# A change to a kernel

A Trainium2 kernel in raw Bass. Each change is traced through the code before it is run; then its result is given, and at the end why.

## The inputs

From the reference program:

~~~python
kernel_name = 'mk_adaln_ffn_d1_seqx_r4_045ed9'
_drawn_inputs = setup_inputs
def setup_inputs(seed: int=0):
    np.random.seed(seed)
    _w = jnp.asarray
    def _rec_inputs():
        import jax
        import jax.numpy as jnp
        _rk = jax.random.key(seed)
        x = -1.394e-06 + 0.9999 * jax.random.normal(jax.random.fold_in(_rk, 1), (64, 64, 512), jnp.float32)
        _lenS = 64 - jax.random.randint(jax.random.fold_in(_rk, 7), (64,), 0, max(1, 64 // 4) + 1, jnp.int32)
        _lenS2 = 64 - jax.random.randint(jax.random.fold_in(_rk, 8), (64,), 0, max(1, 64 // 4) + 1, jnp.int32)
        cond_2048 = -0.00499425 + 1.0058 * jax.random.normal(jax.random.fold_in(_rk, 11), (64, 512), jnp.float32)
        return (x, cond_2048)
    x, cond_2048 = _rec_inputs()
    def _L0_cond_setup():
        import jax, jax.numpy as jnp
        import numpy as np
        B, T, D = (16, 128, 512)
        key = jax.random.key(seed)
        k0, k1, k2, k3 = jax.random.split(key, 4)
        scale = 1.0 / np.sqrt(D)
        return {'initial_state': jax.random.normal(k0, (B, D), jnp.float32), 'inputs': jax.random.normal(k1, (B, T, D), jnp.float32), 'W_ih': jax.random.normal(k2, (D, 3 * D), jnp.float32) * scale, 'W_hh': jax.random.normal(k3, (D, 3 * D), jnp.float32) * scale, 'b_ih': jnp.zeros((3 * D,), jnp.float32), 'b_hh': jnp.zeros((3 * D,), jnp.float32)}
    _L0_cond_all = _L0_cond_setup()
    _L0_cond_in = {k: v for k, v in _L0_cond_all.items() if k in ('W_ih', 'W_hh', 'b_ih', 'b_hh')}
    del _L0_cond_all
    def _L0_ffn_setup():
        import jax, jax.numpy as jnp
        import numpy as np
        EPS = 1e-07
        def per_token_quant_int8(x, eps=EPS):
            absmax = jnp.max(jnp.abs(x), axis=-1, keepdims=True)
            scale = jnp.maximum(absmax, eps) / 127.0
            q = jnp.clip(jnp.round(x / scale), -128, 127).astype(jnp.int8)
            return (q, scale)
        key = jax.random.key(seed)
        k1, k2, k3, k4 = jax.random.split(key, 4)
        B, S, IN, OUT = (4, 1024, 512, 512)
        x = jax.random.normal(k1, (B, S, IN), dtype=jnp.float32)
        weight = jax.random.randint(k2, (OUT, IN), -127, 128, dtype=jnp.int32).astype(jnp.int8)
        w_scale = jax.random.uniform(k3, (OUT, 1), dtype=jnp.float32) * 0.01 + 0.0001
        bias = jax.random.normal(k4, (OUT,), dtype=jnp.float32)
        return {'x': x, 'weight': weight, 'w_scale': w_scale, 'bias': bias}
    _L0_ffn_all = _L0_ffn_setup()
    _L0_ffn_in = {k: v for k, v in _L0_ffn_all.items() if k in ('weight', 'w_scale', 'bias')}
    del _L0_ffn_all
    return {'x': x, 'cond_2048': cond_2048, 'L0_cond_W_ih': _L0_cond_in['W_ih'], 'L0_cond_W_hh': _L0_cond_in['W_hh'], 'L0_cond_b_ih': _L0_cond_in['b_ih'], 'L0_cond_b_hh': _L0_cond_in['b_hh'], 'L0_ffn_weight': _L0_ffn_in['weight'], 'L0_ffn_w_scale': _L0_ffn_in['w_scale'], 'L0_ffn_bias': _L0_ffn_in['bias']}
def setup_inputs(seed=0):
    import zlib
    import numpy as np
    out = dict(_drawn_inputs(seed))
    spreads = {'L0_cond_b_ih': (0.0, 0.1), 'L0_cond_b_hh': (0.0, 0.1)}
    factors = {}
    for name, (base, spread) in spreads.items():
        noise = np.random.default_rng([zlib.crc32(name.encode()), seed]).standard_normal(out[name].shape)
        drawn = base * np.exp(spread * noise) if base else spread * noise
        out[name] = jnp.asarray(drawn.astype(out[name].dtype))
    for name, factor in factors.items():
        out[name] = (out[name] * factor).astype(out[name].dtype)
    return out
~~~

## The kernel

This version passes the check below. Parts that the changes do not touch are left out, as marked.

~~~python
from contextlib import ExitStack
import concourse.bass as bass
from concourse import mybir
def gru_int8_kernel(nc, x_cols, x, h0, W_ih, W_hh_rz, W_hh_n, biases, weight_t, w_scale, ffn_bias, out):
    F32, F32R = mybir.dt.float32, mybir.dt.float32r
    BF16, F16 = mybir.dt.bfloat16, mybir.dt.float16
    I8, I32 = mybir.dt.int8, mybir.dt.int32
    ALU, ACT = mybir.AluOpType, mybir.ActivationFunctionType
    AXIS_X = mybir.AxisListType.X
    B, T, D = x.shape
    P = 128
    K = D // P
    HALF = D // 2
    G = 3 * D
    RZ = 2 * HALF
    PAIRS = T // 2
    BODY = 4
    TRIPS = T // BODY
    FILL = 2
    W_LAST = TRIPS - 3
    PLAIN = 2
    PIECES = [(k, i) for k in range(K) for i in range(3)]
    RING = BODY
    N0 = 2 * RZ
    EPS, QMAX = 1e-7, 127.0
    MAGIC = 1.5 * 2.0 ** 23
    ctx = ExitStack()
    with ctx:
        def sb(name, shape, dt=F32):
            return ctx.enter_context(nc.sbuf_tensor(name, shape, dt))
        def bank(name):
            return ctx.enter_context(nc.psum_tensor(name, [P, 512], F32))
        def sem(name):
            return ctx.enter_context(nc.semaphore(name))
# ... lines 35 to 41 left out
        bias_all = sb("bias_all", [P, 4 * HALF])
# ... lines 43 to 69 left out
        x_raw = sb("x_raw", [P, 2, K, P])
# ... lines 71 to 73 left out
        bias_rows = gi[0:2, 1].rearrange("p t c -> p (t c)")
# ... lines 75 to 96 left out
        tail_ffn16 = sb("tail_ffn16", [P, 2, HALF], F16)
        ps_rz, ps_n, ps_hT = bank("ps_rz"), bank("ps_n"), bank("ps_hT")
        ps_gi = [bank("ps_gi_rz0"), bank("ps_gi_rz1"), bank("ps_gi_n")]
        ps_gi_d, ps_ffn = bank("ps_gi_d"), bank("ps_ffn")
        inv_cols = ps_hT[:, 2 * P:3 * P]
        def gi_bank(p, i):
            if isinstance(p, int) and p == 1 and i < 2:
                return (ps_ffn, ps_gi_d)[i]
            return ps_gi[i]
        gate = ps_n[:, HALF:]
        wih_loaded = [sem(f"wih_loaded{piece}") for piece in range(len(PIECES))]
        whh_rz_loaded = [sem(f"whh_rz_loaded{i}") for i in range(K)]
        whh_n_loaded = [sem(f"whh_n_loaded{j}") for j in range(2)]
        biases_loaded, h0_loaded = sem("biases_loaded"), sem("h0_loaded")
        ffn_consts_loaded, w8_loaded = sem("ffn_consts_loaded"), sem("w8_loaded")
        zeroed, ident_ready = sem("zeroed"), sem("ident_ready")
        warm_ready, x0_lo_ready = sem("warm_ready"), sem("x0_lo_ready")
        ones_ready = sem("ones_ready")
        biases_ready, ffn_w_ready = sem("biases_ready"), sem("ffn_w_ready")
        biases_spread, table_ready = sem("biases_spread"), sem("table_ready")
        wih_hi_ready, wih_lo_ready = sem("wih_hi_ready"), sem("wih_lo_ready")
        x_loaded = [sem("x_loaded0"), sem("x_loaded1")]
        x0_loaded = [sem("x0_loaded0"), sem("x0_loaded1")]
        x0_hi_ready = sem("x0_hi_ready")
        x_hi_ready, x_lo_ready = sem("x_hi_ready"), sem("x_lo_ready")
        gi_done = [sem(f"gi_done{i}") for i in range(3)]
        gi_used = [sem(f"gi_used{i}") for i in range(3)]
        rz_done, n_done = sem("rz_done"), sem("n_done")
        rz_pre_ready, rz_ready = sem("rz_pre_ready"), sem("rz_ready")
        hn_b_ready, r_hn_ready = sem("hn_b_ready"), sem("r_hn_ready")
        n_pre_ready, n_ready = sem("n_pre_ready"), sem("n_ready")
        omz_ready, zh_ready = sem("omz_ready"), sem("zh_ready")
        omz_n_ready, h_ready = sem("omz_n_ready"), sem("h_ready")
        hT_done, hT_ready = sem("hT_done"), sem("hT_ready")
        absmax_ready, absmax_other_ready = sem("absmax_ready"), sem("absmax_other_ready")
# ... lines 132 to 151 left out
        n1_done, n2_done = sem("n1_done"), sem("n2_done")
        p1_sum_ready = sem("p1_sum_ready")
        u2_ready, u2_step_ready = sem("u2_ready"), sem("u2_step_ready")
        u3_ready, v_ready = sem("u3_ready"), sem("v_ready")
        c11_taken, c12_taken, c21_taken, c22_taken = sem("c11_taken"), sem("c12_taken"), sem("c21_taken"), sem("c22_taken")
        n1_taken, n2_taken = sem("n1_taken"), sem("n2_taken")
        x_tok_loaded = [sem("x_tok_loaded0"), sem("x_tok_loaded1")]
        y_stored = [sem("y_stored0"), sem("y_stored1")]
        def wait(eng, semaphore, count):
            if not (isinstance(count, int) and count <= 0):
                eng.wait_ge(semaphore, count)
        LAST = PAIRS - 1
        WARM = 4
        def is_step(t, which):
            return isinstance(t, int) and t == which
        HEADS = [slice(0, B), slice(B, P)]
        def is_wino(trip):
            return not isinstance(trip, int) or trip <= W_LAST
        def after_wino(trip):
            return not isinstance(trip, int) or 0 < trip <= W_LAST + 1
        def has_bias_in_psum(t):
            return isinstance(t, int) and t >= T - 2
        def gi_count(p, i):
            return p + 1 if p < PLAIN else p - (LAST - 1) + PLAIN + (1 if i < 2 else 0)
        def is_pair(p):
            return not isinstance(p, int) or 0 <= p < PAIRS
        def steps(eng, body):
            for trip in range(FILL):
                body(trip)
            with eng.Fori(FILL, TRIPS - 2) as trip:
                body(trip)
            for trip in range(TRIPS - 2, TRIPS):
                body(trip)
        x_steps = x.rearrange("b t d -> t b d")
        out_steps = out.rearrange("b t d -> t b d")
        def finish_y(eng, p, s):
            if is_pair(p):
                eng.wait_ge(acc_scaled_ready, p + 1)
                if isinstance(p, int) and p == 0:
                    eng.wait_ge(ffn_consts_loaded, 32)
                wait(eng, y_ready, p)
                eng.tensor_tensor(ffn16[:], acc_scaled[:], fbias_row[:], ALU.add).then_inc(ffn16_ready, 1)
                eng.wait_ge(ffn16_ready, p + 1)
                eng.wait_ge(x_tok_loaded[s], 16 * (p - s) + 32)
                wait(eng, y_stored[s], 16 * (p - s))
                eng.tensor_tensor(y_tok[:, s], x_tok[:, s], ffn16[:], ALU.add).then_inc(y_ready, 1)
        block = ctx.enter_context(nc.Block())
        @block.sync
        def _(sp):
            def load_x(p, s):
                if is_pair(p):
                    if isinstance(p, int) and p == 2:
                        sp.wait_ge(x0_lo_ready, 2)
                    else:
                        wait(sp, x_hi_ready, p - 2)
                        wait(sp, x_lo_ready, p - 2)
                    sp.dma_start(x_raw[:, s].rearrange("p k n -> p (k n)"),
                                 x_cols[bass.ds(p, 1)].rearrange("a p m -> (a p) m")
                                 ).then_inc(x_loaded[s], 16)
            def load_x_tok(p, s):
                if is_pair(p):
                    wait(sp, y_ready, p - 1)
                    for t2 in range(2):
                        sp.dma_start(x_tok[t2 * B:(t2 + 1) * B, s], x_steps[bass.ds(2 * p + t2, 1)]
                                     ).then_inc(x_tok_loaded[s], 16)
            def store_y(p, s):
                if is_pair(p):
                    sp.wait_ge(y_ready, p + 1)
                    for t2 in range(2):
                        sp.dma_start(out_steps[bass.ds(2 * p + t2, 1)], y_tok[t2 * B:(t2 + 1) * B, s]
                                     ).then_inc(y_stored[s], 16)
            def load_x0(part):
                sp.dma_start(x_raw[:, 0, 2 * part:2 * part + 2].rearrange("p k n -> p (k n)"),
                             x_cols[0, :, 2 * part * P:(2 * part + 2) * P]).then_inc(x0_loaded[part], 16)
            load_x0(0)
            for piece, (k, i) in enumerate(PIECES):
                sp.dma_start(wih[:, i, k], W_ih[i, k]).then_inc(wih_loaded[piece], 16)
                if piece == 1:
                    load_x0(1)
                if piece == 3:
                    load_x(1, 1)
            sp.wait_ge(wih_loaded[7], 16)
            sp.dma_start(h[:, 0], h0[:]).then_inc(h0_loaded, 16)
            for i in range(K):
                sp.dma_start(whh_rz[:, i], W_hh_rz[i]).then_inc(whh_rz_loaded[i], 16)
            for j in range(2):
                sp.dma_start(whh_n[:, 2 * j:2 * j + 2].rearrange("p k n -> p (k n)"), W_hh_n[j]).then_inc(whh_n_loaded[j], 16)
# ... lines 239 to 245 left out
            def body(trip):
                if isinstance(trip, int) and trip == W_LAST + 1:
                    sp.wait_ge(n1_done, W_LAST + 1)
                    for half, rows in enumerate(HEADS):
                        cols = slice(half * HALF, (half + 1) * HALF)
                        sp.dma_start(wscale_half[rows], w_scale[cols].rearrange("n a -> a n").broadcast_to([B, HALF])
                                     ).then_inc(halves_loaded, 16)
                        sp.dma_start(fbias_half[rows], ffn_bias[cols].rearrange("(a n) -> a n", a=1
                                                                                ).broadcast_to([B, HALF])
                                     ).then_inc(halves_loaded, 16)
                        for i in range(2):
                            sp.dma_start(tail_x[rows, i], x_steps[T - 2 + i, :, cols]).then_inc(tail_x_loaded, 16)
                if is_wino(trip):
                    load_x_tok(2 * trip - 1, 1)
                    if isinstance(trip, int) and trip == 0:
                        sp.wait_ge(s_ready, 4)
                    load_x(2 * trip + 4, 0)
# ... lines 263 to 284 left out
        def _(pool):
# ... lines 286 to 289 left out
            def split_x_lo(p, s):
                if is_pair(p):
                    pool.wait_ge(x_hi_ready, p)
                    pool.tensor_tensor(x_lo[:, s], x_raw[:, s], x_hi[:, s].bitcast(F32), ALU.subtract
                                       ).then_inc(x_lo_ready, 1)
            def make_t(i):
                a, b = ((b12, b11), (b22, b11), (b22, b12), (b21, b22))[i]
                pool.tensor_tensor(t_raw[i], a, b, ALU.subtract).then_inc(t_ready, 1)
# ... lines 298 to 306 left out
            def make_s(p, nth):
                pool.wait_ge(x_loaded[0], 8 * p)
                pool.wait_ge(x_loaded[1], 8 * p + 16)
                wait(pool, p3_done, nth)
                a11, a12, a21, a22 = x_raw[:, 0, 0:2], x_raw[:, 0, 2:4], x_raw[:, 1, 0:2], x_raw[:, 1, 2:4]
                pool.tensor_tensor(s_raw[S3], a11, a21, ALU.subtract).then_inc(s_ready, 1)
                pool.tensor_tensor(s_raw[S1], a21, a22, ALU.add).then_inc(s_ready, 1)
                pool.wait_ge(s_ready, 4 * nth + 2)
                pool.tensor_tensor(s_raw[S2], s_raw[S1], a11, ALU.subtract).then_inc(s_ready, 1)
                pool.wait_ge(s_ready, 4 * nth + 3)
                pool.tensor_tensor(s_raw[S4], a12, s_raw[S2], ALU.subtract).then_inc(s_ready, 1)
            def split_s_lo(i, count):
                pool.wait_ge(s_hi_ready, count)
                pool.tensor_tensor(s_lo[:, i], s_raw[i], s_hi[:, i].bitcast(F32), ALU.subtract).then_inc(s_lo_ready, 1)
# ... lines 321 to 342 left out
            def body(trip):
                for s in range(BODY):
                    t = BODY * trip + s
                    pair, ps = 2 * trip + s // 2, s // 2
                    if is_wino(trip) and s == 2:
                        pool.wait_ge(u2_ready, trip + 1)
                        pool.wait_ge(tok_biases_ready, 1)
                        pool.tensor_tensor(u2_step, u2, bias_step, ALU.add).then_inc(u2_step_ready, 1)
                    wait(pool, h_ready, t)
                    pool.wait_ge(rz_ready, t + 1)
                    pool.tensor_tensor(zh[:], rz[:, HALF:RZ], h[:, s % 2], ALU.mult).then_inc(zh_ready, 1)
                    pool.tensor_scalar(omz[:], rz[:, HALF:RZ], -1.0, 1.0, ALU.mult, ALU.add
                                       ).then_inc(omz_ready, 1)
                    if is_wino(trip):
# ... lines 357 to 365 left out
            pool.wait_ge(tail_acc_ready, 1)
            pool.tensor_tensor(tail_scaled[:], tail_acc[:], wscale_half[:], ALU.mult).then_inc(tail_scaled_ready, 1)
            pool.wait_ge(tail_scaled_ready, 1)
            pool.tensor_tensor(tail_ffn16[:, 0], tail_scaled[:], fbias_half[:], ALU.add).then_inc(tail0_ffn16_ready, 1)
            pool.wait_ge(tail0_ffn16_ready, 1)
            pool.tensor_tensor(tail_y[:, 0], tail_x[:, 0], tail_ffn16[:, 0], ALU.add).then_inc(tail0_y_ready, 1)
            pool.wait_ge(last_ffn16_ready, 1)
            pool.wait_ge(x_tok_loaded[0], 16 * (LAST - 1) + 32)
            pool.wait_ge(y_stored[0], 16 * (LAST - 1))
            pool.tensor_tensor(y_tok[:, 0], x_tok[:, 0], ffn16[:], ALU.add).then_inc(last_y_ready, 1)
        @block.scalar
        def _(act):
            act.dma_start(bias_rows, biases[:]).then_inc(biases_loaded, 16)
            act.wait_ge(ones_ready, 1)
            act.activation(inv_wide[:, 0:1], ones[:, 0:1], ACT.Sigmoid).then_inc(table_ready, 1)
            def split_x_hi(p, s, nth=0):
                if is_pair(p):
                    if isinstance(p, int) and p <= PLAIN:
                        wait(act, gi_done[2], p - 1)
                    elif s == 0:
                        act.wait_ge(n1_done, (p - PLAIN) // 2 if isinstance(p, int) else nth)
                    else:
                        act.wait_ge(n2_done, nth + 1)
                    act.wait_ge(x_loaded[s], 8 * (p - s) + 16 * s)
                    act.activation(x_hi[:, s], x_raw[:, s], ACT.Copy).then_inc(x_hi_ready, 1)
            def copy_qT(i, bank_):
                act.wait_ge(tail_qT_done, i + 1)
                act.activation(tail_qT[:, i].rearrange("p j n -> p (j n)"), bank_[:, 0:HALF], ACT.Copy, bias=-MAGIC
                               ).then_inc(tail_qT_ready, 1)
            def copy_hT(t_next, slot):
                act.wait_ge(hT_done, t_next + 1)
                act.activation(hT[:, slot].rearrange("p k b -> p (k b)"), ps_hT[:, 0:2 * P], ACT.Copy
                               ).then_inc(hT_ready, 1)
            for piece, (k, i) in enumerate(PIECES):
                if piece in (0, 2):
                    part = slice(piece, piece + 2)
                    act.wait_ge(x0_loaded[piece // 2], 16)
                    act.activation(x_hi[:, 0, part], x_raw[:, 0, part], ACT.Copy).then_inc(x0_hi_ready, 1)
                act.wait_ge(wih_loaded[piece], 16)
                act.activation(wih_hi[:, k, i * RZ:(i + 1) * RZ], wih[:, i, k], ACT.Copy).then_inc(wih_hi_ready, 1)
                if piece == 4:
                    split_x_hi(1, 1)
            def split_t_hi(i, count):
                act.wait_ge(t_ready, count)
                act.activation(t_hi[:, i], t_raw[i], ACT.Copy).then_inc(t_hi_ready, 1)
            def split_s_hi(nth):
                for i, count in ((S3, 1), (S1, 2), (S2, 3), (S4, 4)):
                    act.wait_ge(s_ready, 4 * nth + count)
                    act.activation(s_hi[:, i], s_raw[i], ACT.Copy).then_inc(s_hi_ready, 1)
            copy_hT(0, 0)
            split_t_hi(T3, 1)
            act.wait_ge(biases_ready, 2)
            for half, tile in enumerate((bias_first, bias_step)):
                for rows in HEADS:
                    act.activation(tile[rows], bias_rzn[HEADS[half], 0:RZ], ACT.Copy).then_inc(tok_biases_copied, 1)
            split_t_hi(T1, 2)
            def body(trip):
                for s in range(BODY):
# ... lines 424 to 429 left out
                    act.wait_ge(rz_pre_ready, t + 1)
                    act.activation(rz[:], ps_rz[:], ACT.Sigmoid).then_inc(rz_ready, 1)
                    if is_step(t, 0):
                        split_x_hi(2, 0)
# ... lines 434 to 439 left out
                    if s % 2 == 0 and is_pair(pair - 1):
                        if isinstance(trip, int) and pair == 1:
                            act.wait_ge(ones_ready, 1)
                        act.wait_ge(inv_ready, pair)
# ... lines 444 to 464 left out
            steps(act, body)
        @block.vector
        def _(dve):
            dve.memset(warm[:], 1.0).then_inc(warm_ready, 1)
            dve.memset(ones[:], 1.0).then_inc(ones_ready, 1)
            for piece, (k, i) in enumerate(PIECES):
                if piece in (0, 2):
                    part = slice(piece, piece + 2)
                    dve.wait_ge(x0_hi_ready, piece // 2 + 1)
                    dve.tensor_tensor(x_lo[:, 0, part], x_raw[:, 0, part], x_hi[:, 0, part].bitcast(F32), ALU.subtract
                                      ).then_inc(x0_lo_ready, 1)
                if piece == 2:
                    dve.wait_ge(biases_spread, 2)
                    dve.tensor_copy(bias_all[:, 0:RZ], ps_rz[:]).then_inc(biases_ready, 1)
                    dve.tensor_copy(bias_all[:, RZ:], ps_n[:]).then_inc(biases_ready, 1)
                cols = slice(i * RZ, (i + 1) * RZ)
                dve.wait_ge(wih_hi_ready, piece + 1)
                dve.tensor_tensor(wih_lo[:, k, cols], wih[:, i, k], wih_hi[:, k, cols].bitcast(F32), ALU.subtract
                                  ).then_inc(wih_lo_ready, 1)
            dve.wait_ge(biases_ready, 2)
            def take_gi(p, ps, i):
                if not is_pair(p):
                    return
                dve.wait_ge(gi_done[i], gi_count(p, i))
                for t2 in range(2):
                    tok = slice(t2 * B, (t2 + 1) * B)
                    for half in ((i,) if i < 2 else (0, 1)):
                        rows = slice(half * B, (half + 1) * B)
                        cols = slice(0, RZ) if i < 2 else slice(RZ, 3 * HALF)
                        src = gi_bank(p, i)[tok, 0:RZ] if i < 2 else gi_bank(p, i)[tok, half * HALF:(half + 1) * HALF]
                        last = dve.tensor_tensor(gi[rows, ps, t2, cols], src, bias_rzn[rows, cols], ALU.add)
                last.then_inc(gi_used[i], 1)
            def take_n(bank_, ps, done, count, taken):
                dve.wait_ge(done, count)
                for t2 in range(2):
                    for half in range(2):
                        rows = slice(half * B, (half + 1) * B)
                        last = dve.tensor_tensor(gi[rows, ps, t2, RZ:], bank_[t2 * B:(t2 + 1) * B, half * HALF:(half + 1) * HALF],
                                                 bias_rzn[rows, RZ:], ALU.add)
                last.then_inc(taken, 1)
            def take_rz(bank_, addend, half, ps, t2):
                tok, rows = slice(t2 * B, (t2 + 1) * B), slice(half * B, (half + 1) * B)
                return dve.tensor_tensor(gi[rows, ps, t2, 0:RZ], bank_[tok], addend[tok], ALU.add)
            def take_c11(nth):
                dve.wait_ge(p2_done, nth + 1)
                for t2 in range(2):
                    last = take_rz(ps_gi[0], p1_sum, 0, 0, t2)
                last.then_inc(c11_taken, 1)
            def take_c12(nth):
                dve.wait_ge(p3_done, nth + 1)
                dve.wait_ge(v_ready, nth + 1)
                for t2 in range(2):
                    last = take_rz(ps_gi[1], v, 1, 0, t2)
                last.then_inc(c12_taken, 1)
            def take_c21(nth):
                dve.wait_ge(p4_done, nth + 1)
                dve.wait_ge(u3_ready, nth + 1)
                for t2 in range(2):
                    last = take_rz(ps_gi[0], u3, 0, 1, t2)
                last.then_inc(c21_taken, 1)
            def take_c22(nth):
                dve.wait_ge(v_ready, nth + 1)
                for t2 in range(2):
                    last = take_rz(ps_gi_d, v, 1, 1, t2)
                last.then_inc(c22_taken, 1)
            def take_p1(nth):
                dve.wait_ge(p1_done, nth + 1)
                dve.wait_ge(tok_biases_ready, 1)
                dve.tensor_tensor(p1_sum, ps_gi[0][:], bias_first, ALU.add).then_inc(p1_sum_ready, 1)
            def make_u2(nth):
                dve.wait_ge(p6_done, nth + 1)
                dve.wait_ge(p1_sum_ready, nth + 1)
                dve.tensor_tensor(u2, ps_gi[1][:], p1_sum, ALU.add).then_inc(u2_ready, 1)
            def make_u3(nth):
                dve.wait_ge(p7_done, nth + 1)
                dve.wait_ge(u2_step_ready, nth + 1)
                dve.tensor_tensor(u3, ps_gi_d[:], u2, ALU.add).then_inc(u3_ready, 1)
            def make_v(nth):
                dve.wait_ge(p5_done, nth + 1)
                dve.wait_ge(u2_step_ready, nth + 1)
                dve.tensor_tensor(v, ps_gi[2][:], u2_step, ALU.add).then_inc(v_ready, 1)
            def split_t_lo(i, count):
                dve.wait_ge(t_hi_ready, count)
                dve.tensor_tensor(t_lo[:, i], t_raw[i], t_hi[:, i].bitcast(F32), ALU.subtract).then_inc(t_lo_ready, 1)
# ... lines 549 to 578 left out
            def row_max(u, buf, t2, ps):
                if not isinstance(u, int) or u >= 0:
                    own, other = slice(t2 * B, (t2 + 1) * B), slice((1 - t2) * B, (2 - t2) * B)
                    dve.wait_ge(h_ready, u + 1)
                    dve.tensor_reduce(absmax[:], h[:, buf], AXIS_X, ALU.max, apply_absolute_value=True
                                      ).then_inc(absmax_ready, 1)
                    dve.wait_ge(absmax_ready, u + 1)
                    dve.tensor_scalar(absmax_other[own], absmax[other], EPS, None, ALU.max
                                      ).then_inc(absmax_other_ready, 1)
                    dve.wait_ge(absmax_other_ready, u + 1)
                    dve.tensor_scalar(scale[own, ps], absmax[own], absmax_other[own], 1.0 / QMAX, ALU.max, ALU.mult
                                      ).then_inc(scale_ready, 1)
            def invert(p, ps, rows, u, nth):
                if is_pair(p):
                    dve.wait_ge(scale_ready, u + 1)
                    wait(dve, inv_wide_ready, nth)
                    dve.reciprocal(inv[rows], scale[rows, ps]).then_inc(inv_ready, 1)
            def tail_step(i):
                buf = (T - 1 + i) % 2
                dve.wait_ge(h_ready, T - 1 + i)
                dve.tensor_reduce(tail_absmax[:, i], h[:, buf], AXIS_X, ALU.max, apply_absolute_value=True
                                  ).then_inc(tail_absmax_ready, 1)
# ... lines 601 to 637 left out
            def scale_acc(p, ps):
                if is_pair(p):
                    dve.wait_ge(ffn_done, p + 1)
                    if isinstance(p, int) and p == 0:
                        dve.wait_ge(ffn_consts_loaded, 32)
                    wait(dve, ffn16_ready, p)
                    dve.scalar_tensor_tensor(acc_scaled[:], ps_ffn[:], scale[:, ps], wscale_row[:],
                                             ALU.mult, ALU.mult).then_inc(acc_scaled_ready, 1)
            for i in range(3):
                take_gi(0, 0, i)
            def body(trip):
                for s in range(BODY):
# ... lines 650 to 692 left out
                    if has_bias_in_psum(t):
                        dve.wait_ge(rz_ready, t + 1)
                        dve.tensor_tensor(gate, ps_n[:, 0:HALF], rz[:, 0:HALF], ALU.mult).then_inc(r_hn_ready, 1)
                    else:
                        dve.tensor_tensor(gate, ps_n[:, 0:HALF], bias_hn, ALU.add
                                          ).then_inc(hn_b_ready, 1)
                        dve.wait_ge(hn_b_ready, t + 1)
                        dve.wait_ge(rz_ready, t + 1)
                        dve.tensor_tensor(gate, gate, rz[:, 0:HALF], ALU.mult).then_inc(r_hn_ready, 1)
# ... lines 702 to 716 left out
                    dve.wait_ge(zh_ready, t + 1)
                    dve.tensor_tensor(h[:, (s + 1) % 2], gate, zh[:], ALU.add).then_inc(h_ready, 1)
                    if isinstance(t, int) and t == 1:
                        dve.wait_ge(w8_loaded, 16)
# ... lines 721 to 728 left out
            dve.wait_ge(last_acc_ready, 1)
            dve.tensor_tensor(ffn16[:], ps_ffn[:], fbias_row[:], ALU.add).then_inc(last_ffn16_ready, 1)
            dve.wait_ge(halves_loaded, 64)
            dve.wait_ge(tail_ffn_done, 2)
            dve.scalar_tensor_tensor(ps_rz[:, 0:HALF], ps_rz[:, 0:HALF], tail_scale[:, 1], wscale_half[:],
                                     ALU.mult, ALU.mult).then_inc(tail1_acc_ready, 1)
            dve.wait_ge(tail1_acc_ready, 1)
            dve.tensor_tensor(tail_ffn16[:, 1], ps_rz[:, 0:HALF], fbias_half[:], ALU.add).then_inc(tail1_ffn16_ready, 1)
            dve.wait_ge(tail1_ffn16_ready, 1)
            dve.wait_ge(tail_x1_ready, 1)
            dve.tensor_tensor(tail_y[:, 1], ps_gi_d[:, HALF:], tail_ffn16[:, 1], ALU.add).then_inc(tail1_y_ready, 1)
        @block.tensor
        def _(pe):
            PARTS = ((x_hi, wih_hi), (x_lo, wih_hi), (x_hi, wih_lo))
            def gi_matmuls(p, ps, i, k_range):
                if not is_pair(p):
                    return
                if k_range[0] == 0:
                    if p == LAST - 1:
                        pe.wait_ge((c21_taken, c12_taken, n2_taken)[i], W_LAST + 1 + (i == 2))
                    elif gi_bank(p, i) is ps_gi[i]:
                        wait(pe, gi_used[i], gi_count(p, i) - 1)
                    pe.wait_ge(x_lo_ready, p)
                cols = slice(i * RZ, (i + 1) * RZ)
                for k in k_range:
                    for part, (xs, ws) in enumerate(PARTS):
                        last = pe.matmul(gi_bank(p, i)[:], xs[:, ps, k], ws[:, k, cols],
                                         start=(k == 0 and part == 0), stop=(k == K - 1 and part == 2))
                if k_range[-1] == K - 1:
                    last.then_inc(gi_done[i], 1)
            def transpose_h(t_next, buf):
                for j in range(2):
                    last = pe.transpose(ps_hT[:, j * P:(j + 1) * P], h[:, buf, j * P:(j + 1) * P], ident[:])
                last.then_inc(hT_done, 1)
            chunks = [(j, half, 2 * half + j) for j in range(2) for half in range(2)]
            def hn_bias(t_next):
                pe.wait_ge(h_ready, t_next)
                for half in range(2):
                    pe.matmul(ps_n[half * B:(half + 1) * B, 0:HALF], ident[:, half * B:half * B + 1].broadcast_to([P, B]), bias_hn,
                              start=True, stop=False)
            def h_products(slot, first, biased=False):
                for i, (j, kh, k) in enumerate(chunks):
                    if first:
                        pe.wait_ge(whh_rz_loaded[i], 16)
                    for half in range(2):
                        last = pe.matmul(ps_rz[half * B:(half + 1) * B, :], hT[:, slot, 2 * j + kh],
                                         whh_rz[:, i, half * RZ:(half + 1) * RZ], start=(i == 0), stop=(i == K - 1))
                last.then_inc(rz_done, 1)
                for i, (j, kh, k) in enumerate(chunks):
                    if first and i % 2 == 0:
                        pe.wait_ge(whh_n_loaded[i // 2], 16)
                    for half in range(2):
                        last = pe.matmul(ps_n[half * B:(half + 1) * B, 0:HALF], hT[:, slot, 2 * j + kh],
                                         whh_n[:, i, half * HALF:(half + 1) * HALF],
                                         start=(i == 0 and not biased), stop=(i == K - 1))
                last.then_inc(n_done, 1)
            def transpose_inv(p):
                if is_pair(p):
                    pe.wait_ge(inv_wide_ready, p + 1)
                    pe.transpose(inv_cols, inv_wide[:], ident[:]).then_inc(inv_cols_done, 1)
            def ffn_products(p):
                if is_pair(p):
                    pe.wait_ge(q_ready, p + 1)
                    wait(pe, acc_scaled_ready, p)
                    for i, (j, kh, k) in enumerate(chunks):
                        last = pe.matmul(ps_ffn[:], q[:, 2 * j + kh], ffn_w[:, k], start=(i == 0), stop=(i == K - 1))
                    last.then_inc(ffn_done, 1)
            def keep_clock(n):
                for _ in range(n):
                    pe.matmul(ps_gi[0][:], warm[:, 0:P], warm[:], start=True, stop=True)
            def transpose_tail_q(i, bank_):
                pe.wait_ge(tail_rounded_ready, i + 1)
                for j in range(2):
                    last = pe.transpose(bank_[:, j * P:(j + 1) * P], tail_rounded[:, i, j * P:(j + 1) * P], ident[:])
                last.then_inc(tail_qT_done, 1)
            def tail_products(i, bank_):
                pe.wait_ge(tail_qT_ready, i + 1)
                for n, (j, kh, k) in enumerate(chunks):
                    for half in range(2):
                        last = pe.matmul(bank_[half * B:(half + 1) * B, 0:HALF], tail_qT[:, i, j, kh * B:(kh + 1) * B],
                                         ffn_w[:, k, half * HALF:(half + 1) * HALF], start=(n == 0), stop=(n == K - 1))
                last.then_inc(tail_ffn_done, 1)
            def late_fill(t):
# ... lines 812 to 822 left out
                    gi_matmuls(LAST, 1, 0, range(2))
                elif t == T - 4:
                    ffn_products(LAST - 3)
                    gi_matmuls(LAST, 1, 0, range(3, K))
                    gi_matmuls(LAST, 1, 1, range(2))
                elif t == T - 3:
                    transpose_inv(LAST - 2)
                    gi_matmuls(LAST, 1, 1, range(3, K))
                    gi_matmuls(LAST, 1, 2, range(K - 1))
                elif t == T - 2:
                    ffn_products(LAST - 2)
                    pe.wait_ge(gi_used[0], PLAIN + 2)
                    keep_clock(4)
                    transpose_inv(LAST - 1)
                    keep_clock(2)
                else:
                    pe.wait_ge(gi_used[1], PLAIN + 2)
                    transpose_tail_q(0, ps_gi[1])
                    ffn_products(LAST - 1)
                    pe.wait_ge(gi_used[2], PLAIN + 1)
                    tail_products(0, ps_gi[2])
                    keep_clock(4)
            def later_fill(t):
                if t == T - 7:
                    gi_matmuls(LAST - 1, 0, 1, range(1, 2))
                elif t == T - 6:
                    gi_matmuls(LAST - 1, 0, 2, range(1, 2))
                elif t == T - 5:
                    gi_matmuls(LAST, 1, 0, range(2, 3))
                elif t == T - 4:
                    gi_matmuls(LAST, 1, 1, range(2, 3))
                elif t == T - 3:
                    gi_matmuls(LAST, 1, 2, range(K - 1, K))
                else:
                    keep_clock(3)
            def product(bank_, a_hi, a_lo, w_hi, w_lo, first, final):
                for part, (xs, ws) in enumerate(((a_hi, w_hi), (a_lo, w_hi), (a_hi, w_lo))):
                    last = pe.matmul(bank_[:], xs, ws, start=(first and part == 0), stop=(final and part == 2))
                return last
            def by_w(bank_, a, c, k, col, first, final):
                cols = slice(col * RZ, (col + 1) * RZ)
                return product(bank_, x_hi[:, a, c], x_lo[:, a, c], wih_hi[:, k, cols], wih_lo[:, k, cols], first, final)
            def by_t(bank_, a_hi, a_lo, i, c, first, final):
                return product(bank_, a_hi, a_lo, t_hi[:, i, c], t_lo[:, i, c], first, final)
            def p1(trip, c):
                if c == 0:
                    if after_wino(trip):
                        pe.wait_ge(c21_taken, trip)
                    else:
                        pe.wait_ge(gi_used[0], PLAIN)
                    pe.wait_ge(x_lo_ready, 2 * trip + 2)
                last = by_w(ps_gi[0], 0, c, c, 0, c == 0, c == 1)
                if c == 1:
                    last.then_inc(p1_done, 1)
            def p2(trip, c):
                if c == 0:
                    pe.wait_ge(p1_sum_ready, trip + 1)
                last = by_w(ps_gi[0], 0, 2 + c, 2 + c, 0, c == 0, c == 1)
                if c == 1:
                    last.then_inc(p2_done, 1)
            def p6(trip, c):
                if c == 0:
                    if after_wino(trip):
                        pe.wait_ge(c12_taken, trip)
                    else:
                        pe.wait_ge(gi_used[1], PLAIN)
                        pe.wait_ge(t_lo_ready, 2)
                    pe.wait_ge(s_lo_ready, 4 * trip + 2)
                last = by_t(ps_gi[1], s_hi[:, S2, c], s_lo[:, S2, c], T2, c, c == 0, c == 1)
                if c == 1:
                    last.then_inc(p6_done, 1)
            def p7(trip, c):
                if c == 0 and after_wino(trip):
                    pe.wait_ge(c22_taken, trip)
                last = by_t(ps_gi_d, s_hi[:, S3, c], s_lo[:, S3, c], T3, c, c == 0, c == 1)
                if c == 1:
                    last.then_inc(p7_done, 1)
            def p4(trip, c):
                if c == 0:
                    pe.wait_ge(c11_taken, trip + 1)
                    pe.wait_ge(x_lo_ready, 2 * trip + 3)
                    if not after_wino(trip):
                        pe.wait_ge(t_lo_ready, 4)
                last = by_t(ps_gi[0], x_hi[:, 1, 2 + c], x_lo[:, 1, 2 + c], T4, c, c == 0, c == 1)
                if c == 1:
                    last.then_inc(p4_done, 1)
            def p5(trip, c):
                if c == 0:
                    pe.wait_ge(n2_taken, trip + 1)
                    pe.wait_ge(s_lo_ready, 4 * trip + 3)
                    if not after_wino(trip):
                        pe.wait_ge(t_lo_ready, 3)
                last = by_t(ps_gi[2], s_hi[:, S1, c], s_lo[:, S1, c], T1, c, c == 0, c == 1)
                if c == 1:
                    last.then_inc(p5_done, 1)
            def p3(trip, c):
                if c == 0:
                    pe.wait_ge(n1_taken, trip + 1)
                    pe.wait_ge(s_lo_ready, 4 * trip + 4)
                last = product(ps_gi[1], s_hi[:, S4, c], s_lo[:, S4, c], wih_hi[:, 2 + c, RZ:N0], wih_lo[:, 2 + c, RZ:N0],
                               c == 0, c == 1)
                if c == 1:
                    last.then_inc(p3_done, 1)
            def n1(trip, c):
                if c == 0:
                    pe.wait_ge(u2_ready, trip + 1)
                last = by_w(ps_gi[1], 0, c, c, 2, c == 0, c == K - 1)
                if c == K - 1:
                    last.then_inc(n1_done, 1)
            def n2(trip):
                if after_wino(trip):
                    pe.wait_ge(v_ready, trip)
                else:
                    pe.wait_ge(gi_used[2], PLAIN - 1)
                    pe.wait_ge(x_lo_ready, PLAIN - 1)
                for c in range(K):
                    last = by_w(ps_gi[2], 1, c, c, 2, c == 0, c == K - 1)
                last.then_inc(n2_done, 1)
# ... lines 941 to 962 left out
            def wino_rest(trip, s):
                if s == 0:
                    p1(trip, 0)
                elif s == 1:
                    p7(trip, 1)
                elif s == 2:
                    p2(trip, 1)
                else:
                    p4(trip, 1)
            def first_gi(piece, part):
                k, i = PIECES[piece]
                xs, ws = PARTS[part]
                last = pe.matmul(ps_gi[i][:], xs[:, 0, k], ws[:, k, i * RZ:(i + 1) * RZ],
                                 start=(k == 0 and part == 0), stop=(k == K - 1 and part == 2))
                if k == K - 1 and part == 2:
                    last.then_inc(gi_done[i], 1)
            def second_gi(n):
                k, i = n // 2, n % 2
                if n == 0:
                    pe.wait_ge(x_lo_ready, 1)
                for part, (xs, ws) in enumerate(PARTS):
                    last = pe.matmul((ps_ffn, ps_gi_d)[i][:], xs[:, 1, k], ws[:, k, i * RZ:(i + 1) * RZ],
                                     start=(k == 0 and part == 0), stop=(k == K - 1 and part == 2))
                if k == K - 1:
                    last.then_inc(gi_done[i], 1)
            def spread_biases():
                def rows_of(bank_, cols, vec, first, final):
                    for half in range(2):
                        last = pe.matmul(bank_[half * B:(half + 1) * B, cols], ident[0:2, half:half + 1].broadcast_to([2, B]),
                                         vec, start=first, stop=final)
                    return last
                in_rz, in_n = slice(0, RZ), slice(RZ, 3 * HALF)
                hh_rz, hh_n = slice(3 * HALF, 3 * HALF + RZ), slice(3 * HALF + RZ, 6 * HALF)
                pe.wait_ge(ident_ready, 1)
                pe.wait_ge(biases_loaded, 16)
                rows_of(ps_rz, slice(0, RZ), bias_rows[:, in_rz], True, False)
                rows_of(ps_rz, slice(0, RZ), bias_rows[:, hh_rz], False, True).then_inc(biases_spread, 1)
                rows_of(ps_n, slice(0, HALF), bias_rows[:, in_n], True, True)
                rows_of(ps_n, slice(HALF, RZ), bias_rows[:, hh_n], True, True).then_inc(biases_spread, 1)
            pe.wait_ge(warm_ready, 1)
            for _ in range(WARM):
                pe.matmul(ps_ffn[:], warm[:, 0:P], warm[:], start=True, stop=True)
            spread_biases()
            for piece in range(len(PIECES)):
                pe.wait_ge(wih_hi_ready, piece + 1)
                if piece == 6:
                    pe.wait_ge(x0_hi_ready, 2)
                first_gi(piece, 0)
                if piece in (0, 6):
                    pe.wait_ge(x0_lo_ready, piece // 6 + 1)
                first_gi(piece, 1)
                if piece > 0:
                    pe.wait_ge(wih_lo_ready, piece)
                    first_gi(piece - 1, 2)
                if 5 <= piece < 11:
                    second_gi(piece - 5)
            pe.wait_ge(wih_lo_ready, len(PIECES))
# ... lines 1020 to 1025 left out
            def body(trip):
                for s in range(BODY):
# ... lines 1028 to 1030 left out
                    if is_step(t, 0):
                        pe.wait_ge(biases_ready, 2)
                    h_products(s, is_step(t, 0), has_bias_in_psum(t))
                    if is_wino(trip):
                        wino_fill(trip, s)
# ... lines 1036 to 1038 left out
                    else:
                        late_fill(t)
                    if is_step(t, T - 1):
                        continue
                    pe.wait_ge(h_ready, t + 1)
                    transpose_h(t + 1, (s + 1) % 2)
                    if is_wino(trip):
                        wino_rest(trip, s)
                    elif is_step(t, T - 8):
                        gi_matmuls(LAST - 1, 0, 0, range(1))
                    else:
                        later_fill(t)
                    if isinstance(t, int) and has_bias_in_psum(t + 1):
                        hn_bias(t + 1)
            steps(pe, body)
            keep_clock(12)
            pe.wait_ge(hT_ready, T)
            transpose_tail_q(1, ps_hT)
            keep_clock(3)
            pe.wait_ge(tail_rounded_ready, 2)
            tail_products(1, ps_rz)
def kernel(x, cond_2048, L0_cond_W_ih, L0_cond_W_hh, L0_cond_b_ih, L0_cond_b_hh,
           L0_ffn_weight, L0_ffn_w_scale, L0_ffn_bias):
    import numpy as np
    import concourse.bacc as bacc
    from concourse.bass_utils import run_bass_kernel_spmd
    b, t, d = x.shape
    x_cols = np.ascontiguousarray(
        np.asarray(x).reshape(b, t // 2, 2, d // 128, 128).transpose(1, 4, 3, 2, 0)).reshape(t // 2, 128, -1)
    rows = d // 128
    weight_t = np.ascontiguousarray(np.asarray(L0_ffn_weight).T).view(np.int32)
    weight_t = np.ascontiguousarray(weight_t.reshape(rows, 128, -1).transpose(1, 0, 2)).reshape(128, -1)
    def gate_columns(w):
        g = np.asarray(w).reshape(d, 3, 2, d // 2)
        return [m.reshape(rows, 128, d) for m in (g[:, :2, 0], g[:, :2, 1], g[:, 2])]
    def gate_halves(v):
        return np.asarray(v).reshape(3, 2, d // 2).transpose(1, 0, 2).reshape(2, -1)
    order = [2 * half + j for j in range(2) for half in range(2)]
    hh0, hh1, hhn = [m[order] for m in gate_columns(L0_cond_W_hh)]
    arrays = {
        "x_cols": x_cols, "x": np.asarray(x), "h0": np.ascontiguousarray(np.asarray(cond_2048).reshape(b, 2, d // 2).transpose(1, 0, 2)).reshape(2 * b, -1),
        "W_ih": np.ascontiguousarray(np.stack(gate_columns(L0_cond_W_ih))),
        "W_hh_rz": np.concatenate([hh0, hh1], axis=2),
        "W_hh_n": np.ascontiguousarray(hhn.reshape(2, 2, 128, d).transpose(0, 2, 1, 3)).reshape(2, 128, -1),
        "biases": np.concatenate([gate_halves(L0_cond_b_ih), gate_halves(L0_cond_b_hh)], axis=1),
        "weight_t": weight_t,
        "w_scale": np.asarray(L0_ffn_w_scale), "ffn_bias": np.asarray(L0_ffn_bias),
    }
    nc = bacc.Bacc("TRN2", target_bir_lowering=False, num_devices=1)
    args = [nc.dram_tensor(n, a.shape, mybir.dt.from_np(a.dtype), kind="ExternalInput").ap()
            for n, a in arrays.items()]
    out = nc.dram_tensor("out", x.shape, mybir.dt.float32, kind="ExternalOutput").ap()
# ... lines 1091 to 1094 left out
~~~

## The check

Each version is built for the chip and then run in the instruction-level simulator with its race detector on. The run must end, and the outputs must be finite and agree with the reference within bounds. A version can fail by a data race, a semaphore race, a deadlock, NaN or inf, wrong values, a read of memory that it has not written, or a refusal by the build. The simulator fills memory that was never written with NaN and refuses most reads of bytes that still belong to an earlier tile. The race detector takes semaphore waits and drains, with what follows from them, as order. Queue order serves between TensorE's matmuls and transposes, except in the row-tile case below; on another engine it does not order a compute instruction's write after an earlier compute instruction's read, whatever the distance. It also counts as data races, when nothing orders them, two engines on one PSUM bank and 32-partition quadrant, reads included; two matmuls from different row tiles of one tiling mode into one bank and quadrant; and two Pool instructions in which different Q7 cores both read or both write the same 16 partitions, the cores being counted from each operand's start partition. A wait on an engine's compute instruction covers its earlier compute instructions. Most reads of SBUF or PSUM bytes last written under another tensor's name are refused, padding included.

## Change 1, to the kernel above

~~~diff
--- before.py
+++ after.py
@@ -114,6 +114,7 @@
         ones_ready = sem("ones_ready")
         biases_ready, ffn_w_ready = sem("biases_ready"), sem("ffn_w_ready")
         biases_spread, table_ready = sem("biases_spread"), sem("table_ready")
+        bias_rz_summed = sem("bias_rz_summed")
         wih_hi_ready, wih_lo_ready = sem("wih_hi_ready"), sem("wih_lo_ready")
         x_loaded = [sem("x_loaded0"), sem("x_loaded1")]
         x0_loaded = [sem("x0_loaded0"), sem("x0_loaded1")]
@@ -161,7 +162,7 @@
             if not (isinstance(count, int) and count <= 0):
                 eng.wait_ge(semaphore, count)
         LAST = PAIRS - 1
-        WARM = 4
+        WARM = 6
         def is_step(t, which):
             return isinstance(t, int) and t == which
         HEADS = [slice(0, B), slice(B, P)]
@@ -170,7 +171,7 @@
         def after_wino(trip):
             return not isinstance(trip, int) or 0 < trip <= W_LAST + 1
         def has_bias_in_psum(t):
-            return isinstance(t, int) and t >= T - 2
+            return isinstance(t, int) and t == T - 1
         def gi_count(p, i):
             return p + 1 if p < PLAIN else p - (LAST - 1) + PLAIN + (1 if i < 2 else 0)
         def is_pair(p):
@@ -223,7 +224,6 @@
             def load_x0(part):
                 sp.dma_start(x_raw[:, 0, 2 * part:2 * part + 2].rearrange("p k n -> p (k n)"),
                              x_cols[0, :, 2 * part * P:(2 * part + 2) * P]).then_inc(x0_loaded[part], 16)
-            load_x0(0)
             for piece, (k, i) in enumerate(PIECES):
                 sp.dma_start(wih[:, i, k], W_ih[i, k]).then_inc(wih_loaded[piece], 16)
                 if piece == 1:
@@ -375,9 +375,10 @@
             pool.tensor_tensor(y_tok[:, 0], x_tok[:, 0], ffn16[:], ALU.add).then_inc(last_y_ready, 1)
         @block.scalar
         def _(act):
-            act.dma_start(bias_rows, biases[:]).then_inc(biases_loaded, 16)
+            act.dma_start(x_raw[:, 0, 0:2].rearrange("p k n -> p (k n)"), x_cols[0, :, 0:2 * P]).then_inc(x0_loaded[0], 16)
             act.wait_ge(ones_ready, 1)
             act.activation(inv_wide[:, 0:1], ones[:, 0:1], ACT.Sigmoid).then_inc(table_ready, 1)
+            act.dma_start(bias_rows, biases[:]).then_inc(biases_loaded, 16)
             def split_x_hi(p, s, nth=0):
                 if is_pair(p):
                     if isinstance(p, int) and p <= PLAIN:
@@ -474,13 +475,16 @@
                     dve.tensor_tensor(x_lo[:, 0, part], x_raw[:, 0, part], x_hi[:, 0, part].bitcast(F32), ALU.subtract
                                       ).then_inc(x0_lo_ready, 1)
                 if piece == 2:
-                    dve.wait_ge(biases_spread, 2)
-                    dve.tensor_copy(bias_all[:, 0:RZ], ps_rz[:]).then_inc(biases_ready, 1)
-                    dve.tensor_copy(bias_all[:, RZ:], ps_n[:]).then_inc(biases_ready, 1)
+                    dve.wait_ge(biases_loaded, 16)
+                    dve.tensor_tensor(bias_rows[:, 0:RZ], bias_rows[:, 0:RZ], bias_rows[:, 3 * HALF:3 * HALF + RZ], ALU.add
+                                      ).then_inc(bias_rz_summed, 1)
                 cols = slice(i * RZ, (i + 1) * RZ)
                 dve.wait_ge(wih_hi_ready, piece + 1)
                 dve.tensor_tensor(wih_lo[:, k, cols], wih[:, i, k], wih_hi[:, k, cols].bitcast(F32), ALU.subtract
                                   ).then_inc(wih_lo_ready, 1)
+            dve.wait_ge(biases_spread, 2)
+            dve.tensor_copy(bias_all[:, 0:RZ], ps_rz[:]).then_inc(biases_ready, 1)
+            dve.tensor_copy(bias_all[:, RZ:], ps_n[:]).then_inc(biases_ready, 1)
             dve.wait_ge(biases_ready, 2)
             def take_gi(p, ps, i):
                 if not is_pair(p):
@@ -854,7 +858,7 @@
                 elif t == T - 3:
                     gi_matmuls(LAST, 1, 2, range(K - 1, K))
                 else:
-                    keep_clock(3)
+                    hn_bias(T - 1)
             def product(bank_, a_hi, a_lo, w_hi, w_lo, first, final):
                 for part, (xs, ws) in enumerate(((a_hi, w_hi), (a_lo, w_hi), (a_hi, w_lo))):
                     last = pe.matmul(bank_[:], xs, ws, start=(first and part == 0), stop=(final and part == 2))
@@ -986,24 +990,23 @@
                 if k == K - 1:
                     last.then_inc(gi_done[i], 1)
             def spread_biases():
-                def rows_of(bank_, cols, vec, first, final):
+                def rows_of(bank_, cols, vec):
                     for half in range(2):
                         last = pe.matmul(bank_[half * B:(half + 1) * B, cols], ident[0:2, half:half + 1].broadcast_to([2, B]),
-                                         vec, start=first, stop=final)
+                                         vec, start=True, stop=True)
                     return last
-                in_rz, in_n = slice(0, RZ), slice(RZ, 3 * HALF)
-                hh_rz, hh_n = slice(3 * HALF, 3 * HALF + RZ), slice(3 * HALF + RZ, 6 * HALF)
                 pe.wait_ge(ident_ready, 1)
                 pe.wait_ge(biases_loaded, 16)
-                rows_of(ps_rz, slice(0, RZ), bias_rows[:, in_rz], True, False)
-                rows_of(ps_rz, slice(0, RZ), bias_rows[:, hh_rz], False, True).then_inc(biases_spread, 1)
-                rows_of(ps_n, slice(0, HALF), bias_rows[:, in_n], True, True)
-                rows_of(ps_n, slice(HALF, RZ), bias_rows[:, hh_n], True, True).then_inc(biases_spread, 1)
+                rows_of(ps_n, slice(0, HALF), bias_rows[:, RZ:3 * HALF])
+                rows_of(ps_n, slice(HALF, RZ), bias_rows[:, 3 * HALF + RZ:]).then_inc(biases_spread, 1)
+                pe.wait_ge(bias_rz_summed, 1)
+                rows_of(ps_rz, slice(0, RZ), bias_rows[:, 0:RZ]).then_inc(biases_spread, 1)
             pe.wait_ge(warm_ready, 1)
             for _ in range(WARM):
                 pe.matmul(ps_ffn[:], warm[:, 0:P], warm[:], start=True, stop=True)
-            spread_biases()
             for piece in range(len(PIECES)):
+                if piece == 2:
+                    spread_biases()
                 pe.wait_ge(wih_hi_ready, piece + 1)
                 if piece == 6:
                     pe.wait_ge(x0_hi_ready, 2)
@@ -1048,8 +1051,6 @@
                         gi_matmuls(LAST - 1, 0, 0, range(1))
                     else:
                         later_fill(t)
-                    if isinstance(t, int) and has_bias_in_psum(t + 1):
-                        hn_bias(t + 1)
             steps(pe, body)
             keep_clock(12)
             pe.wait_ge(hT_ready, T)
~~~

### Trace

1. The hunks in order.
- A new semaphore `bias_rz_summed`.
- `WARM` goes from 4 to 6: more matmuls into `ps_ffn`.
- `has_bias_in_psum` is true only at T-1 instead of T-2 and T-1.
- SP loses `load_x0(0)`.
- ACT's first DMA is now the load of `x_raw[:, 0, 0:2]` with `x0_loaded[0]`; the bias DMA moves behind the table activation.
- DVE at piece 2 adds two parts of `bias_rows` in place, and the copies of `ps_rz`/`ps_n` into `bias_all` move behind the loop.
- `later_fill`'s else branch is `hn_bias(T - 1)` instead of `keep_clock(3)`.
- `spread_biases` has single-matmul groups with a new wait, and is called at piece 2.
- The `hn_bias(t + 1)` call at the end of the PE body is gone.

2. Sizes. B=64, T=64, D=512, P=128, HALF=256, RZ=512, K=4, 12 pieces, TRIPS=16, W_LAST=13, PAIRS=32. `bias_rows` views `gi[0:2, 1]` as [2, 1536]: input r,z at 0:512, input n at 512:768, hidden r,z at 768:1280, hidden n at 1280:1536. `gate_halves` concatenated gives this layout. The new slices `RZ:3 * HALF`, `3 * HALF + RZ:` and `0:RZ` are 256, 256 and 512 wide, matching the `ps_n` halves and `ps_rz`.

3. The moved x0 load. Does any reader lose its wait? ACT piece 0 does `act.wait_ge(x0_loaded[piece // 2], 16)`, and the one DMA increments that semaphore by 16. DVE reads `x_raw[:, 0, part]` only after `x0_hi_ready`, which follows ACT's read. The next writer of slot 0 is pair 2's load, behind `sp.wait_ge(x0_lo_ready, 2)`, so after both readers. Part 1 still comes from SP at piece 1. Source slice and destination are those of the old helper with part=0.

4. The bias DMA on ACT now follows `act.wait_ge(ones_ready, 1)`. DVE gives `ones_ready` as its second instruction with no wait in front, so the DMA is issued. A DMA issued from ACT is plain here, with no cast.

5. The in-place add on DVE. It waits `biases_loaded` at 16, the full count of the only DMA on it, so all 1536 columns have landed. Both inputs and the output start at partition 0, so the different-quadrant case for two SBUF inputs does not arise. Input 0 and output are exactly the same elements; `tensor_tensor` has no two-port split on one source. Does PE read while DVE writes? The n matmuls read columns 512:768 and 1280:1536; the write covers 0:512. The r,z matmul comes after `pe.wait_ge(bias_rz_summed, 1)`. No overlap is unordered.

6. Later writes of those bytes. `take_gi(1, 1, ...)` overwrites `gi[..., 1]`, also wide enough to hit partitions 0 and 1. DVE passes `dve.wait_ge(biases_spread, 2)` first. Both increments come from PE after it read all three parts, and the second came after the DVE sum. So the PE read and the DVE's own earlier access are both ordered before the overwrite.

7. Start-up cycle question: PE at piece 2 waits for DVE; does DVE wait for PE?
- PE pieces 0 and 1 need `wih_hi_ready` 1 and 2, `x0_lo_ready` 1, `wih_lo_ready` 1.
- DVE piece 0 needs `x0_hi_ready` 1 and `wih_hi_ready` 1; piece 1 needs `wih_hi_ready` 2; piece 2 needs `x0_hi_ready` 2, then `biases_loaded`. All come from ACT and DMA.
- ACT's loop waits on loads alone; at piece 4 `split_x_hi(1, 1)` has `wait(act, gi_done[2], 0)`, which is skipped, then `x_loaded[1]` at 16 from SP's `load_x(1, 1)`, whose counts are -1 and skipped.
- SP waits `wih_loaded[7]`, a DMA.

DVE's loop no longer depends on PE, so `bias_rz_summed` always arrives. After its loop DVE waits `biases_spread` 2, which PE gave at piece 2. PE's wait behind its loop, `wih_lo_ready` 12, also precedes that DVE wait in DVE's order. The Pool's set-up is partly left out; `ident_ready` is asked for later by PE than before, and nothing PE does in pieces 0 and 1 as printed is needed for it to be reached earlier. No cycle appears.

8. Later `biases_ready`. ACT uses `bias_rzn` after `act.wait_ge(biases_ready, 2)`; DVE uses it after its own wait; PE waits it at step 0 before `h_products` overwrites `ps_rz` and `ps_n`. Between the spread at piece 2 and the DVE copies, the printed PE writes go to `ps_gi`, `ps_ffn`, `ps_gi_d`, and the hT transposes have their own bank. So both banks hold the biases until copied, without a bank conflict. Lines 1020 to 1025 are left out and untouched.

9. PSUM flags in the spread. Every matmul has `start=True, stop=True`. The second `ps_n` group clears bits of the bank, not data, as the Trainium skill's PSUM page states; nothing accumulates there, so the first half keeps its values. All have contraction rows from partition 0, one row tile; the two halves write quadrants 0-1 and 2-3. Sum before spread is one fp32 add, in place of the accumulation.

10. `WARM` 6: all start groups in `ps_ffn` on the same engine; `second_gi(0)` restarts that bank at k=0, so nothing remains of the warm data.

11. The last steps. Trips 14 and 15 are plain integers, t=56..63.
- t=61: PE runs `later_fill`'s T-3 branch, with no `hn_bias(62)`.
- t=62: `h_products(..., biased=False)` starts `ps_n` with `start=True`. DVE takes the else path: adds `bias_hn` into `gate`, `hn_b_ready` reaches 63, wait is t+1=63, met by steps 0..62. It then multiplies by r, incrementing `r_hn_ready` once as on either path.
- After `pe.wait_ge(h_ready, 63)`, `later_fill(62)` reaches the else; other values 57..61 have named branches, 56 goes to the T-8 branch, and 63 continued. So `hn_bias(63)` is called exactly once.
- t=63: `biased=True` accumulates on it, and DVE reads with no added bias. Both sides test the same function, so the bias is added once per step.

12. Does `hn_bias(63)` race with DVE or ACT on `ps_n`? It waits `h_ready` 63, increment of `dve.tensor_tensor(h[...], gate, zh[:], ALU.add)`, the last DVE read of that bank at step 62; ACT's tanh precedes it through the value chain, though those lines are left out. For the added gate write at t=62, n products depend on hT and thereby on `h_ready` 62, after the old gate reads. `bias_hn` was still read by PE after step 62 earlier, so its bytes live long enough.

13. Removed `keep_clock(3)` wrote `ps_gi[0]` only and carried no wait. No printed line reads its result.

14. `bias_rz_summed` has one increment and one wait, so no semaphore race. `biases_spread` still has two increments from one engine and a wait for 2. Left-out lines of the bodies cannot be judged further.

15. Weighing: the riskiest new access is the in-place sum into `gi[0:2, 1]`, closed by `dve.wait_ge(biases_loaded, 16)` before and `pe.wait_ge(bias_rz_summed, 1)` after. The next is the T-2 path, closed by the matching `has_bias_in_psum` tests. No fault found; the forecast is that it passes.

Verdict before the run: it passes the check (chance of passing: 90 in 100).

### Result

The version passed the check.

## Why change 1 passed

A near version failed with a data race:

~~~text
PsumBankConflict: PSUM bank conflict (core 0): DVE READ(ps_n) and the earlier PE WRITE(ps_n) both use PSUM bank 1, partitions 0-31, and nothing orders them: the earlier instruction is PE instruction #2367 and engine DVE is only synchronized with PE instructions through #2360.
Prior Instruction I-2625 :  PE Matmult wait:S[hn_b_ready]>=63 out=[dt.float32@ps_n_set:[[512, 64], [1, 256]]] in=[dt.float32@bias_all_set+768:[[1024, 128], [1, 256]], dt.float32@ident_set:[[128, 128], [0, 64]]] start_tensor_calc=True stop_tensor_calc=False tile_size=(128, 64) tile_position=(0, 0) 
[cut]
~~~

From that version to this one:

~~~diff
--- before.py
+++ after.py
@@ -767,5 +767,5 @@
             chunks = [(j, half, 2 * half + j) for j in range(2) for half in range(2)]
             def hn_bias(t_next):
-                pe.wait_ge(hn_b_ready, t_next)
+                pe.wait_ge(h_ready, t_next)
                 for half in range(2):
                     pe.matmul(ps_n[half * B:(half + 1) * B, 0:HALF], ident[:, half * B:half * B + 1].broadcast_to([P, B]), bias_hn,
@@ -837,6 +837,5 @@
                     ffn_products(LAST - 2)
                     pe.wait_ge(gi_used[0], PLAIN + 2)
-                    keep_clock(2)
-                    hn_bias(T - 1)
+                    keep_clock(4)
                     transpose_inv(LAST - 1)
                     keep_clock(2)
@@ -860,5 +859,5 @@
                     gi_matmuls(LAST, 1, 2, range(K - 1, K))
                 else:
-                    keep_clock(3)
+                    hn_bias(T - 1)
             def product(bank_, a_hi, a_lo, w_hi, w_lo, first, final):
                 for part, (xs, ws) in enumerate(((a_hi, w_hi), (a_lo, w_hi), (a_hi, w_lo))):
~~~

The place where this could most easily have broken is the seeding of `ps_n` for step T-1 = 63. `hn_bias(T - 1)` writes columns 0:HALF of all four quadrants of that bank, in which VectorE works during step 62: it adds `bias_hn` into `gate`, multiplies by r, and last reads `gate` in `dve.tensor_tensor(h[:, (s + 1) % 2], gate, zh[:], ALU.add).then_inc(h_ready, 1)`.

The line that keeps it right is `pe.wait_ge(h_ready, t_next)`. With `t_next` = 63 it is met only when that last VectorE access of step 62 is complete. At the new place the body's `pe.wait_ge(h_ready, t + 1)`, which PE passes before `later_fill`, already gives the same order.

The near version waited `hn_b_ready` at 63 and issued the seed within step 62's `late_fill`. That semaphore comes from the first of the VectorE accesses, so the columns 0:HALF had been read but the bank was still in use. The message shows this: a PE matmul into `ps_n` waiting `hn_b_ready` >= 63, against an unordered "DVE READ(ps_n)", likely the multiply by r or the final add.

The deciding rule is the bank and 32-partition quadrant rule, reads included, whichever columns are touched. It comes from the message and from the Trainium skill's PSUM page.

On a chip. No chip run of this version is shown, and a pass in the simulator leaves that open.

The trace in hindsight. Step 12 decided it: `h_ready` 63 follows the last VectorE read of the bank at step 62.

One sentence of step 6 is false as worded: the first `biases_spread` increment comes after PE read the two n parts only, and the second after the r,z part. The conclusion holds, because VectorE waits for 2.

Step 7 (Pool set-up, `ident_ready`) and step 12 (ACT's tanh) leaned partly on left-out lines and said so; step 8 left lines 1020 to 1025 aside. The pass settles those doubts for the simulator, and step 15's about the in-place bias sum.

Step 15 ranked that sum as riskiest and the T-2 path next; the near version's failure lay in the placing and wait of `hn_bias`.

To carry over. When a matmul that seeds a PSUM bank is moved earlier, check that its wait covers the other engine's last access to that bank and quadrant, not just the last access to the same columns.
